# A change to a kernel

A Trainium2 kernel in Tile. Each change is traced through the code before it is run; then its result is given, and at the end why.

## The inputs

From the reference program:

~~~python
kernel_name = 'mk_xattn_ffn_d1_seqx_r4_6da7fd'
~~~

The reference program's inputs, by name, type and shape:

~~~text
x: float32 [16, 256, 512]
ctx_2048: float32 [16, 256, 512]
mask_Bx1x2048_fk1: float32 [16, 1, 512]
L0_xattn_Wq: float32 [256, 256]
L0_xattn_bq: float32 [256]
L0_xattn_Wk: float32 [256, 256]
L0_xattn_bk: float32 [256]
L0_xattn_Wv: float32 [256, 256]
L0_xattn_bv: float32 [256]
L0_ffn_lut: float32 [16]
L0_ffn_gate_idx: int32 [1376, 512]
L0_ffn_up_idx: int32 [1376, 512]
L0_ffn_down_idx: int32 [512, 1376]
~~~

## The kernel

This version passes the check below.

~~~python
from collections import defaultdict
from contextlib import ExitStack
import concourse.bass as bass
import concourse.tile as tile
from concourse import mybir
from concourse.masks import make_identity
from concourse._compat import with_exitstack
F32 = mybir.dt.float32
I32 = mybir.dt.int32
AF = mybir.ActivationFunctionType
ALU = mybir.AluOpType
AX = mybir.AxisListType
PSUM = bass.MemoryType.PSUM
DRAM = bass.MemoryType.DRAM
@with_exitstack
def kernel_body(
    ctx: ExitStack,
    tc: tile.TileContext,
    x: bass.AP,
    src: bass.AP,
    mask: bass.AP,
    wqT: bass.AP,
    bq: bass.AP,
    wkT: bass.AP,
    bk: bass.AP,
    wvT: bass.AP,
    bv: bass.AP,
    lut: bass.AP,
    gate_idxT: bass.AP,
    up_idxT: bass.AP,
    down_idxT: bass.AP,
    out: bass.AP,
):
    nc = tc.nc
    P = 128
    B, C, T = x.shape
    HEADS, D = 16, 16
    LUT = lut.shape[0]
    INTER = gate_idxT.shape[1]
    NEG = 1.0e6
    EPS = 1e-5
    QK = 0.25
    NCH = T // P
    NCC = C // P
    NK = B * NCC
    NU = 2 * NK
    NH = T // P
    NO = (INTER + P - 1) // P
    AHEAD = 7
    NSTEP = NCH * NU
    PIECE = INTER // 4
    ctx.enter_context(tc.manual_schedule())
    cpool = ctx.enter_context(tc.tile_pool(name="const", bufs=1))
    wpool = ctx.enter_context(tc.tile_pool(name="ffnw", bufs=1))
    rpool = ctx.enter_context(tc.tile_pool(name="res", bufs=2))
    xpool = ctx.enter_context(tc.tile_pool(name="xT", bufs=3))
    dpool = ctx.enter_context(tc.tile_pool(name="dram", bufs=1, space=DRAM))
    ps_a = ctx.enter_context(tc.tile_pool(name="ps_a", bufs=2, space=PSUM))
    ps_b = ctx.enter_context(tc.tile_pool(name="ps_b", bufs=4, space=PSUM))
    ident = cpool.tile([P, P], F32, tag="ident", name="ident")
    make_identity(nc, ident)
    eps = cpool.tile([P, 1], F32, tag="eps", name="eps")
    nc.vector.memset(eps, EPS)
    lut_b = cpool.tile([P, LUT], F32, tag="lut", name="lut_b")
    lut_x = cpool.tile([P, LUT // 2], I32, tag="lutx", name="lut_x")
    wg = wpool.tile([P, NH, INTER], F32, tag="wg", name="wg")
    wu = wpool.tile([P, NH, INTER], F32, tag="wu", name="wu")
    x2_d = [dpool.tile([P, T], F32, tag=f"x2_{k}", name=f"x2_{k}") for k in range(NK)]
    def row_stats(pool, mv, xt, name):
        st = pool.tile([P, 6], F32, tag="bn", name=f"bn_{name}")
        nc.vector.bn_stats(st, xt)
        nc.vector.bn_aggr(mv, st)
    def row_rstd(mv, rstd, nmr):
        nc.scalar.activation(rstd, mv[:, :, 1], AF.Sqrt, bias=eps)
        nc.vector.reciprocal(rstd, rstd)
        nc.vector.scalar_tensor_tensor(nmr, mv[:, :, 0], -1.0, rstd, ALU.mult, ALU.mult)
    lut_i = lut_b.bitcast(I32)
    def look_up(pool, dst, it, name):
        rows, n = it.shape
        v = nc.vector
        def new(tag):
            return pool.tile([P, n], I32, tag=tag, name=f"{tag}_{name}")[:rows]
        m, ops = [], []
        def low():
            m.append(new("b0"))
            v.tensor_scalar(m[0], it, 31, 31, ALU.logical_shift_left, ALU.arith_shift_right)
        def bit(i):
            m.append(new(f"b{i}"))
            v.tensor_scalar(m[i], it, 1 << i, None, ALU.bitwise_and)
        ops.append(low)
        for i in range(1, 4):
            ops.append(lambda i=i: bit(i))
        d = dst.bitcast(I32)
        got = {}
        def leaf(k, to):
            a, c = lut_x[:rows, k : k + 1], lut_i[:rows, 2 * k : 2 * k + 1]
            v.tensor_scalar(to, m[0], a, c, ALU.bitwise_and, ALU.bitwise_xor)
            got[k] = to
        def join(level, k, k2):
            v.copy_predicated(got[k], m[level], got[k2])
        ops.append(lambda: leaf(0, d))
        ops.append(lambda: leaf(1, new("ta")))
        ops.append(lambda: join(1, 0, 1))
        ops.append(lambda: leaf(2, new("tb")))
        ops.append(lambda: leaf(3, new("ta")))
        ops.append(lambda: join(1, 2, 3))
        ops.append(lambda: join(2, 0, 2))
        ops.append(lambda: leaf(4, new("tb")))
        ops.append(lambda: leaf(5, new("ta")))
        ops.append(lambda: join(1, 4, 5))
        ops.append(lambda: leaf(6, new("tc")))
        ops.append(lambda: leaf(7, new("ta")))
        ops.append(lambda: join(1, 6, 7))
        ops.append(lambda: join(2, 4, 6))
        ops.append(lambda: join(3, 0, 4))
        return ops
    xTs = {}
    def load_x2(pool, n, t):
        xt = pool.tile([P, T], F32, tag="x2", name=f"x2_{n}_{t}", bufs=4)
        nc.sync.dma_start(xt, x2_d[4 * n + t])
        return xt
    def prep_stats(pool, n):
        mv = pool.tile([P, 4, 2], F32, tag="mv", name=f"mv_{n}")
        rstd = pool.tile([P, 4], F32, tag="rs", name=f"rs_{n}")
        nmr = pool.tile([P, 4], F32, tag="nr", name=f"nr_{n}")
        xts = [load_x2(pool, n, t) for t in range(4)]
        for t in range(4):
            row_stats(pool, mv[:, t, :], xts[t], f"f{n}_{t}")
        row_rstd(mv, rstd, nmr)
        xTs[n] = xpool.tile([P, NH, 4 * P], F32, tag="xT", name=f"xT_{n}")
        xns = {}
        def norm(t):
            xns[t] = pool.tile([P, T], F32, tag="xn2", name=f"xn2_{n}_{t}", bufs=2)
            nc.vector.tensor_scalar(
                xns[t], xts[t], rstd[:, t : t + 1], nmr[:, t : t + 1], ALU.mult, ALU.add
            )
        def turn(t):
            pt = ps_b.tile([P, 512], F32, tag="b", name=f"pt_{n}_{t}")
            xn = xns.pop(t)
            for h in range(NH):
                nc.tensor.transpose(
                    pt[:, h * P : (h + 1) * P], xn[:, h * P : (h + 1) * P], ident
                )
            nc.scalar.copy(
                xTs[n][:, :, t * P : (t + 1) * P], pt.rearrange("p (h r) -> p h r", r=P)
            )
        return norm, turn
    with ExitStack() as att:
        ac = att.enter_context(tc.tile_pool(name="att_const", bufs=1))
        p1 = att.enter_context(tc.tile_pool(name="att1", bufs=1))
        p2 = att.enter_context(tc.tile_pool(name="att2", bufs=2))
        pp = att.enter_context(tc.tile_pool(name="att_p", bufs=3))
        lp = att.enter_context(tc.tile_pool(name="lookup", bufs=1))
        wq = ac.tile([P, NCC, C], F32, tag="wq", name="wq")
        wk = ac.tile([P, NCC, C], F32, tag="wk", name="wk")
        wv = ac.tile([P, NCC, C], F32, tag="wv", name="wv")
        bvb = ac.tile([P, C], F32, tag="bvb", name="bvb")
        rows = ac.tile([B * NCH + 2 * NCC, P], F32, tag="rows", name="rows")
        cols = ac.tile([P, B * NCH + 2 * NCC], F32, tag="cols", name="cols")
        bqc = cols[:, B * NCH : B * NCH + NCC]
        bkc = cols[:, B * NCH + NCC : B * NCH + 2 * NCC]
        mrows = ac.tile([P, T], F32, tag="mrows", name="mrows")
        mq16, mk16 = mrows[0:B], mrows[32 : 32 + B]
        zeros, ones = mrows[64:80], mrows[96:104]
        mcomp = ac.tile([P, B, 32], F32, tag="mcomp", name="mcomp")
        mv1 = ac.tile([P, NK, 2], F32, tag="mv1", name="mv1")
        rstd1 = ac.tile([P, NK], F32, tag="rstd1", name="rstd1")
        nmr1 = ac.tile([P, NK], F32, tag="nmr1", name="nmr1")
        qps = [ac.tile([P, T], F32, tag=f"qp{i}", name=f"qp{i}") for i in range(4)]
        kps = [ac.tile([P, T], F32, tag=f"kp{i}", name=f"kp{i}") for i in range(4)]
        vas = [ac.tile([P, NCH, HEADS, 32], F32, tag=f"va{i}", name=f"va{i}") for i in range(2)]
        qds = [dpool.tile([8, 32, T], F32, tag=f"qd{i}", name=f"qd{i}") for i in range(2)]
        kds = [dpool.tile([8, 32, T], F32, tag=f"kd{i}", name=f"kd{i}") for i in range(2)]
        def eight(row):
            return row.rearrange("p (o t) -> p o t", o=1).to_broadcast([1, 8, T])
        def stats1(b):
            for o in range(NCC):
                xs = rpool.tile([P, T], F32, tag="x2", name=f"xs_{b}_{o}", bufs=4)
                nc.sync.dma_start(xs, x[b, o * P : (o + 1) * P, :])
                row_stats(p2, mv1[:, b * NCC + o, :], xs, f"a{b}_{o}")
        def rstd1_of(lo, hi):
            at = slice(lo * NCC, hi * NCC)
            row_rstd(mv1[:, at, :], rstd1[:, at], nmr1[:, at])
        inp = {}
        def load_b(b):
            xn = p2.tile([P, NCC, T], F32, tag="xn", name=f"xn_{b}")
            nc.sync.dma_start(xn, x[b].rearrange("(o p) t -> p o t", p=P))
            cx = p2.tile([P, NCC, T], F32, tag="ctx", name=f"ctx_{b}")
            nc.sync.dma_start(cx, src[b].rearrange("(o p) t -> p o t", p=P))
            mb = p2.tile([P, T], F32, tag="mb", name=f"mb_{b}")
            nc.sync.dma_start(mb, mask[b, 0].partition_broadcast(P))
            inp[b] = (cx, xn, mb)
        def norm1(b, eng):
            xn = inp[b][1]
            for o in range(NCC):
                i = b * NCC + o
                eng.tensor_scalar(
                    xn[:, o, :], xn[:, o, :], rstd1[:, i : i + 1], nmr1[:, i : i + 1],
                    ALU.mult, ALU.add,
                )
        nc.gpsimd.memset(zeros, 0.0)
        nc.gpsimd.memset(ones, 1.0)
        nc.gpsimd.dma_start(
            rows[0 : B * NCH], mask.rearrange("b o (c p) -> (b o c) p", p=P)
        )
        for i, w in enumerate((bq, bk)):
            at = B * NCH + NCC * i
            nc.gpsimd.dma_start(rows[at : at + NCC], w.rearrange("(o p) -> o p", p=P))
        nc.gpsimd.dma_start(mq16, mask[:, 0, :])
        nc.gpsimd.dma_start(mk16, mask[:, 0, :])
        load_b(0)
        nc.sync.dma_start(wk, wkT.rearrange("(o p) n -> p o n", p=P))
        nc.sync.dma_start(wq, wqT.rearrange("(o p) n -> p o n", p=P))
        for i in range(2):
            for d in (qds[i], kds[i]):
                nc.sync.dma_start(
                    d[:, 16:32, :].rearrange("h r t -> r h t"),
                    zeros.rearrange("r (o t) -> r o t", o=1).to_broadcast([16, 8, T]),
                )
            nc.sync.dma_start(kds[i][:, 17, :], ones)
        nc.sync.dma_start(wv, wvT.rearrange("(o p) n -> p o n", p=P))
        nc.sync.dma_start(bvb, bv.partition_broadcast(P))
        nc.sync.dma_start(lut_b, lut.partition_broadcast(P))
        for t in vas:
            nc.gpsimd.memset(t, 1.0)
        for h in range(8):
            nc.gpsimd.dma_start(
                mcomp[16 * h : 16 * (h + 1)], mask[:, 0, :].rearrange("b (a f) -> a b f", f=32)
            )
        for o in range(NCC):
            row_stats(p2, mv1[:, o, :], inp[0][1][:, o, :], f"a0_{o}")
        rstd1_of(0, 1)
        norm1(0, nc.vector)
        nc.vector.tensor_scalar(mq16, mq16, NEG, None, ALU.mult)
        nc.vector.tensor_scalar(mk16, mk16, -1.0, None, ALU.add)
        pc = ps_b.tile([P, 512], F32, tag="b", name="pcols")
        n = B * NCH + 2 * NCC
        nc.tensor.transpose(pc[:, :n], rows, ident[:n, :n])
        nc.vector.tensor_copy(cols, pc[:, :n])
        nc.vector.tensor_scalar(bqc, bqc, QK, None, ALU.mult)
        def lut_diff():
            pairs = lut_i.rearrange("p (k two) -> p two k", two=2)
            nc.vector.tensor_tensor(lut_x, pairs[:, 0], pairs[:, 1], ALU.bitwise_xor)
        nat = {}
        def project(k, which):
            b, oc = divmod(k, NCC)
            cx, xn, mb = inp[b]
            w, src_t = (wk, cx) if which == "k" else (wq, xn)
            ps = ps_b.tile([P, 512], F32, tag="b", name=f"p{which}_{k}")
            for o in range(NCC):
                nc.tensor.matmul(
                    ps, w[:, o, oc * P : (oc + 1) * P], src_t[:, o, :],
                    start=(o == 0), stop=(o == NCC - 1),
                )
            t = p1.tile([P, T], F32, tag=f"nat{which}", name=f"nat{which}_{k}")
            if which == "k":
                nc.scalar.activation(t, ps, AF.Identity, bias=bkc[:, oc : oc + 1])
            else:
                nc.scalar.activation(t, ps, AF.Identity, bias=bqc[:, oc : oc + 1], scale=QK)
            nc.gpsimd.tensor_tensor(t, t, mb, ALU.mult)
            nat[which, k] = t
        def send(k, which):
            b = k // NCC
            d, m16 = (kds, mk16) if which == "k" else (qds, mq16)
            nc.sync.dma_start(d[k % 2][:, 16, :], eight(m16[b : b + 1]))
            nc.sync.dma_start(d[k % 2][:, 0:16, :], nat.pop((which, k)))
        def fetch(k, e):
            i = 2 * (k % 2) + e
            for d, tiles in ((kds, kps), (qds, qps)):
                nc.sync.dma_start(tiles[i], d[k % 2].rearrange("(j e) r t -> e j r t", e=2)[e])
        def project_v(k, i):
            b, half = divmod(k, 2)
            cx = inp[b][0]
            c = 2 * half + i
            ps = ps_b.tile([P, 512], F32, tag="b", name=f"pv_{b}_{c}")
            for o in range(NCC):
                nc.tensor.matmul(
                    ps[:, :C], cx[:, o, c * P : (c + 1) * P], wv[:, o, :],
                    start=(o == 0), stop=(o == NCC - 1),
                )
            vt = p2.tile([P, C], F32, tag="vt", name=f"vt_{b}_{c}")
            nc.scalar.copy(vt, ps[:, :C])
            nc.gpsimd.tensor_tensor(vt, vt, bvb, ALU.add)
            v4 = vt.rearrange("p (h e d) -> p e h d", e=2, d=D)
            a4 = vas[b % 2][:, c].rearrange("p (h e) d -> p e h d", e=2)
            m = cols[:, b * NCH + c : b * NCH + c + 1]
            for e in range(2):
                nc.gpsimd.tensor_scalar(
                    a4[:, e, :, 16 * e : 16 * e + 16], v4[:, e], m, None, ALU.mult
                )
        nms, pts, us = {}, {}, {}
        def scores(sa, sb):
            ua, ca = divmod(sa, NCH) if sa is not None else (None, None)
            ub, cb = divmod(sb, NCH) if sb is not None else (None, None)
            if ca == 0:
                nms[ua] = p2.tile([P, 4, NCH], F32, tag="nm", name=f"nm_{ua}")
            if sb is not None:
                pts[sb] = pp.tile([P, 4, T], F32, tag="pt", name=f"pt_{ub}_{cb}")
            pairs = []
            for half in range(2):
                pa = None
                pbs = {}
                if sa is not None:
                    pa = ps_a.tile([P, 2, 512], F32, tag="a", name=f"pa_{ua}_{ca}_{half}")
                for jj in range(2):
                    if sa is not None:
                        j = 2 * half + jj
                        at = slice(32 * j, 32 * j + 32)
                        nc.tensor.matmul(
                            pa[:, jj, :], qps[ua % 4][at, ca * P : (ca + 1) * P],
                            kps[ua % 4][at, :], start=True, stop=True,
                        )
                    if sb is not None:
                        j = 2 * (1 - half) + jj
                        at = slice(32 * j, 32 * j + 32)
                        pb = ps_b.tile([P, 512], F32, tag="b", name=f"pb_{ub}_{cb}_{j}")
                        nc.tensor.matmul(
                            pb, kps[ub % 4][at, cb * P : (cb + 1) * P],
                            qps[ub % 4][at, :], start=True, stop=True,
                        )
                        pbs[j] = pb
                pairs.append((half, pa, pbs))
            for half, pa, pbs in pairs:
                if pa is not None:
                    nc.vector.tensor_reduce(
                        nms[ua][:, 2 * half : 2 * half + 2, ca], pa, AX.X, ALU.max, negate=True
                    )
                for j, pb in pbs.items():
                    nc.scalar.activation(pts[sb][:, j, :], pb, AF.Exp)
        def turn_max(u):
            ps = ps_b.tile([P, 512], F32, tag="b", name=f"pmx_{u}")
            nm = nms.pop(u).rearrange("p j c -> p (j c)")
            nc.tensor.transpose(ps[: 4 * NCH, :P], nm, ident)
            mx = p2.tile([4 * NCH, P], F32, tag="mx", name=f"mx_{u}")
            nc.scalar.copy(mx, ps[: 4 * NCH, :P])
            nc.sync.dma_start(
                qps[u % 4][17 : P : 32, :].rearrange("j (c t) -> j c t", t=P), mx
            )
        def apply_v(u, half):
            k, e = divmod(u, 2)
            b, oc = divmod(k, NCC)
            ps = ps_b.tile([P, 512], F32, tag="b", name=f"pv_{u}_{half}")
            for i in range(2):
                c = 2 * half + i
                pt = pts.pop(NCH * u + c)
                for j in range(4):
                    nc.tensor.matmul(
                        ps[32 * j : 32 * j + 32, :], vas[b % 2][:, c, 8 * oc + 2 * j + e, :],
                        pt[:, j, :], start=(i == 0), stop=(i == 1),
                    )
            us[u, half] = rpool.tile([P, T], F32, tag=f"us{half}", name=f"us_{u}_{half}", bufs=3 - 2 * half)
            nc.scalar.copy(us[u, half], ps)
        dens, rbs = {}, {}
        def add_halves(u):
            a, b = us[u, 0], us.pop((u, 1))
            nc.gpsimd.tensor_tensor(a, a, b, ALU.add)
        def take_sums(k, e):
            if e == 0:
                dens[k] = p2.tile([P, 32], F32, tag="den", name=f"den_{k}")
            s = us[2 * k + e, 0][16 * (1 - e) : P : 32, :]
            nc.sync.dma_start(
                dens[k][64 * e : 64 * e + 64, :], s.rearrange("j (a f) -> j a f", f=32)
            )
        def merge(k):
            a, b = us[2 * k, 0], us.pop((2 * k + 1, 0))
            for j in range(4):
                at = slice(32 * j + 16, 32 * j + 32)
                nc.sync.dma_start(a[at, :], b[at, :])
        def invert(k):
            d = dens[k]
            nc.vector.reciprocal(d, d)
            nc.vector.tensor_tensor(d, d, mcomp[:, k // NCC, :], ALU.mult)
        def send_sums(k):
            d = dens.pop(k)
            rd = dpool.tile([8, T], F32, tag=f"rd{k % 2}", name=f"rd_{k}")
            for e in range(2):
                nc.sync.dma_start(
                    rd.rearrange("(j e) t -> e j t", e=2)[e], d[64 * e : 64 * e + 64, :]
                )
            rbs[k] = rd
        def spread_sums(k):
            rb = rpool.tile([P, T], F32, tag="rb", name=f"rb_{k}", bufs=1)
            nc.sync.dma_start(
                rb, rbs[k].rearrange("h (o t) -> h o t", o=1).to_broadcast([8, 16, T])
            )
            b, oc = divmod(k, NCC)
            xr = rpool.tile([P, T], F32, tag="xr", name=f"xr_{k}", bufs=1)
            nc.sync.dma_start(xr, x[b, oc * P : (oc + 1) * P, :])
            rbs[k] = (rb, xr)
        def finish_rows(k):
            rb, xr = rbs.pop(k)
            u = us.pop((2 * k, 0))
            nc.gpsimd.tensor_tensor(u, u, rb, ALU.mult)
            nc.gpsimd.tensor_tensor(u, u, xr, ALU.add)
            nc.sync.dma_start(x2_d[k], u)
        lumps, after = defaultdict(list), defaultdict(list)
        for u in range(NU):
            lumps[4 * u + 2].append(lambda u=u: apply_v(u, 0))
            lumps[4 * u + 4].append(lambda u=u: apply_v(u, 1))
            after[4 * u + 5].append(lambda u=u: add_halves(u))
        for k in range(NK):
            t = 8 * k
            lumps[t - 17].append(lambda k=k: project(k, "k"))
            lumps[t - 13].append(lambda k=k: project(k, "q"))
            lumps[t - 15].append(lambda k=k: project_v(k, 0))
            lumps[t - 11].append(lambda k=k: project_v(k, 1))
            lumps[t - 3].append(lambda k=k: turn_max(2 * k))
            lumps[t + 1].append(lambda k=k: turn_max(2 * k + 1))
            after[t - 15].append(lambda k=k: send(k, "k"))
            after[t - 12].append(lambda k=k: send(k, "q"))
            after[t - 10].append(lambda k=k: fetch(k, 0))
            after[t - 8].append(lambda k=k: fetch(k, 1))
            after[t + 6].append(lambda k=k: take_sums(k, 0))
            after[t + 10].append(lambda k=k: (take_sums(k, 1), merge(k)))
            after[t + 12].append(lambda k=k: invert(k))
            after[t + 13].append(lambda k=k: send_sums(k))
            after[t + 14].append(lambda k=k: spread_sums(k))
            after[t + 16].append(lambda k=k: finish_rows(k))
        for b in range(1, B):
            after[16 * b - 26].append(lambda b=b: load_b(b))
            after[16 * b - 19].append(lambda b=b: norm1(b, nc.gpsimd))
            after[-14 + b if b < 4 else 4 * (b - 4)].append(lambda b=b: stats1(b))
        for lo, hi in ((1, 4), (4, 10), (10, B)):
            s = -10 if lo == 1 else 4 * (hi - 4) - 3
            after[s].append(lambda lo=lo, hi=hi: rstd1_of(lo, hi))
        after[-10].append(lut_diff)
        pieces = [
            (w, idx, h, k)
            for k in range(4)
            for w, idx in ((wg, gate_idxT), (wu, up_idxT))
            for h in range(NH)
        ]
        EARLY = 24
        its = {}
        def load_piece(pool, i):
            w, idx, h, k = pieces[i]
            it = pool.tile([P, PIECE], I32, tag="idx", name=f"idx_{i}", bufs=2)
            nc.sync.dma_start(it, idx[h * P : (h + 1) * P, k * PIECE : (k + 1) * PIECE])
            its[i] = it
        def lookups(pool, lo, hi):
            load_piece(pool, lo)
            for i in range(lo, hi):
                w, idx, h, k = pieces[i]
                ops = look_up(pool, w[:, h, k * PIECE : (k + 1) * PIECE], its.pop(i), f"{i}")
                if i + 1 < hi:
                    load_piece(pool, i + 1)
                for op in ops:
                    op()
                    yield
        early = lookups(lp, 0, EARLY)
        blocks = {}
        for s in range(min(min(after), min(lumps)), NSTEP + 2):
            sa = s + AHEAD if 0 <= s + AHEAD < NSTEP else None
            sb = s if 0 <= s < NSTEP else None
            if sa is not None or sb is not None:
                scores(sa, sb)
            for fn in lumps.pop(s, ()):
                fn()
            for fn in after.pop(s, ()):
                fn()
            if s >= -AHEAD:
                for _ in range(2 if s % 8 else 1):
                    next(early, None)
            if s in (NSTEP - 17, NSTEP - 9):
                n = (s - NSTEP + 17) // 8
                blocks[n] = prep_stats(rpool, n)
            if s >= NSTEP - 16:
                n, t2 = divmod(s - NSTEP + 16, 8)
                if n < 2:
                    if t2 % 2 == 0:
                        blocks[n][0](t2 // 2)
                    else:
                        blocks[n][1](t2 // 2)
        for s in sorted(lumps):
            for fn in lumps[s]:
                fn()
        for s in sorted(after):
            for fn in after[s]:
                fn()
        for _ in early:
            pass
    with ExitStack() as ffn:
        wd_pool = ffn.enter_context(tc.tile_pool(name="wd", bufs=1))
        lp = ffn.enter_context(tc.tile_pool(name="lookup2", bufs=1))
        f1 = ffn.enter_context(tc.tile_pool(name="ffn1", bufs=1))
        wd = wd_pool.tile([P, NO, T], F32, tag="wd", name="wd")
        nblocks = NK // 4
        FIRST = 3
        def rows_of(o):
            return min(P, INTER - o * P)
        def lookups_d():
            for o in range(NO):
                rows = rows_of(o)
                it = lp.tile([P, T], I32, tag="idx", name=f"idx_d{o}", bufs=2)
                nc.sync.dma_start(it[:rows], down_idxT[o * P : o * P + rows, :])
                for op in look_up(lp, wd[:rows, o, :], it[:rows], f"d{o}"):
                    op()
                    yield
        hts = {n: [] for n in range(nblocks)}
        def gate_up(n, o):
            rows = rows_of(o)
            at = slice(o * P, o * P + rows)
            ps = ps_a.tile([P, 2, 512], F32, tag="a", name=f"pgu_{n}_{o}")
            for i, w in enumerate((wg, wu)):
                for h in range(NH):
                    nc.tensor.matmul(
                        ps[:rows, i, :], w[:, h, at], xTs[n][:, h, :],
                        start=(h == 0), stop=(h == NH - 1),
                    )
            sg = rpool.tile([P, 4 * P], F32, tag="us0", name=f"sg_{n}_{o}", bufs=3)
            nc.scalar.activation(sg[:rows], ps[:rows, 0, :], AF.Silu)
            ht = f1.tile([P, 4 * P], F32, tag="ht", name=f"ht_{n}_{o}", bufs=FIRST * NO + 2)
            nc.vector.tensor_tensor(ht[:rows], sg[:rows], ps[:rows, 1, :], ALU.mult)
            hts[n].append((ht, rows))
        def down(n):
            hs = hts.pop(n)
            xrs = []
            for t in range(4):
                xrs.append(f1.tile([P, T], F32, tag="xd", name=f"xd_{n}_{t}", bufs=2))
                nc.sync.dma_start(xrs[t], x2_d[4 * n + t])
                po = ps_b.tile([P, 512], F32, tag="b", name=f"po_{n}_{t}")
                for o, (ht, rows) in enumerate(hs):
                    nc.tensor.matmul(
                        po, ht[:rows, t * P : (t + 1) * P], wd[:rows, o, :],
                        start=(o == 0), stop=(o == NO - 1),
                    )
                ob = rpool.tile([P, T], F32, tag=("rb", "xr")[t % 2], name=f"ob_{n}_{t}", bufs=1)
                nc.vector.tensor_tensor(ob, po, xrs[t], ALU.add)
                b, o = divmod(4 * n + t, NCC)
                nc.sync.dma_start(out[b, o * P : (o + 1) * P, :], ob)
        def preparing(n):
            fn = {}
            def at(i):
                if n >= nblocks:
                    return
                if i == 0:
                    fn["norm"], fn["turn"] = prep_stats(rpool, n)
                elif 1 <= i <= 8:
                    fn["turn" if i % 2 == 0 else "norm"]((i - 1) // 2)
            return at
        late = lookups(lp, EARLY, len(pieces))
        late_d = lookups_d()
        def fill(n):
            for _ in range(n):
                if next(late, 1) == 1:
                    next(late_d, None)
        prep = preparing(2)
        for i in range(9):
            prep(i)
        for o in range(NO):
            for n in range(FIRST):
                gate_up(n, o)
                fill(11)
        for _ in late:
            pass
        for _ in late_d:
            pass
        for n in range(FIRST):
            xTs.pop(n)
        prep = preparing(FIRST)
        for n in range(FIRST):
            down(n)
            for i in range(3 * n, 3 * n + 3):
                prep(i)
        for n in range(FIRST, nblocks):
            prep = preparing(n + 1)
            for o in range(NO):
                gate_up(n, o)
                prep(o)
            xTs.pop(n)
            down(n)
_INS = [
    ("x", False),
    ("ctx_2048", False),
    ("mask_Bx1x2048_fk1", False),
    ("L0_xattn_Wq", True),
    ("L0_xattn_bq", False),
    ("L0_xattn_Wk", True),
    ("L0_xattn_bk", False),
    ("L0_xattn_Wv", True),
    ("L0_xattn_bv", False),
    ("L0_ffn_lut", False),
    ("L0_ffn_gate_idx", True),
    ("L0_ffn_up_idx", True),
    ("L0_ffn_down_idx", True),
]
_OUTS = [((16, 256, 512), "float32")]
def kernel(**inputs):
    import numpy as _np
    import concourse.bacc as _bacc
    import concourse.tile as _tile
    from concourse import mybir as _mybir
    from concourse.bass_utils import run_bass_kernel_spmd as _run
    nc = _bacc.Bacc("TRN2", target_bir_lowering=False, num_devices=1)
    arrays, args = {}, []
    for name, turned in _INS:
        a = _np.asarray(inputs[name])
        a = _np.ascontiguousarray(a.T if turned else a)
        arrays[f"in_{name}_dram"] = a
        args.append(
            nc.dram_tensor(
                f"in_{name}_dram", a.shape, _mybir.dt.from_np(a.dtype), kind="ExternalInput"
            ).ap()
        )
    for i, (shape, dtype) in enumerate(_OUTS):
        dt = _mybir.dt.from_np(_np.dtype(dtype))
        args.append(nc.dram_tensor(f"out_{i}_dram", shape, dt, kind="ExternalOutput").ap())
    with _tile.TileContext(nc) as tc:
        kernel_body(tc, *args)
    r = _run(nc, [arrays], core_ids=[0])
    return r.results[0]["out_0_dram"]
~~~

## The check

Each version is built for the chip and then run in the instruction-level simulator with its race detector on. The run must end, and the outputs must be finite and agree with the reference within bounds. A version can fail by a data race, a semaphore race, a deadlock, NaN or inf, wrong values, a read of memory that it has not written, or a refusal by the build. The simulator fills memory that was never written with NaN and refuses most reads of bytes that still belong to an earlier tile. Tile gives a tile its slot at its first write; tiles of one tag take their slots in the order in which the code first writes them, while other ready work may be reordered; a deadlock over slots is found when the kernel is built.

## Change 1, to the kernel above

~~~diff
--- before.py
+++ after.py
@@ -161,7 +161,7 @@
         bkc = cols[:, B * NCH + NCC : B * NCH + 2 * NCC]
         mrows = ac.tile([P, T], F32, tag="mrows", name="mrows")
         mq16, mk16 = mrows[0:B], mrows[32 : 32 + B]
-        zeros, ones = mrows[64:80], mrows[96:104]
+        ones = mrows[96:104]
         mcomp = ac.tile([P, B, 32], F32, tag="mcomp", name="mcomp")
         mv1 = ac.tile([P, NK, 2], F32, tag="mv1", name="mv1")
         rstd1 = ac.tile([P, NK], F32, tag="rstd1", name="rstd1")
@@ -171,13 +171,16 @@
         vas = [ac.tile([P, NCH, HEADS, 32], F32, tag=f"va{i}", name=f"va{i}") for i in range(2)]
         qds = [dpool.tile([8, 32, T], F32, tag=f"qd{i}", name=f"qd{i}") for i in range(2)]
         kds = [dpool.tile([8, 32, T], F32, tag=f"kd{i}", name=f"kd{i}") for i in range(2)]
-        def eight(row):
-            return row.rearrange("p (o t) -> p o t", o=1).to_broadcast([1, 8, T])
+        def times(row, n):
+            return row.rearrange("p (o t) -> p o t", o=1).to_broadcast([1, n, T])
+        xss = {}
+        def load_xs(b):
+            for o in range(NCC):
+                xss[b, o] = rpool.tile([P, T], F32, tag="x2", name=f"xs_{b}_{o}", bufs=4)
+                nc.sync.dma_start(xss[b, o], x[b, o * P : (o + 1) * P, :])
         def stats1(b):
             for o in range(NCC):
-                xs = rpool.tile([P, T], F32, tag="x2", name=f"xs_{b}_{o}", bufs=4)
-                nc.sync.dma_start(xs, x[b, o * P : (o + 1) * P, :])
-                row_stats(p2, mv1[:, b * NCC + o, :], xs, f"a{b}_{o}")
+                row_stats(p2, mv1[:, b * NCC + o, :], xss.pop((b, o)), f"a{b}_{o}")
         def rstd1_of(lo, hi):
             at = slice(lo * NCC, hi * NCC)
             row_rstd(mv1[:, at, :], rstd1[:, at], nmr1[:, at])
@@ -198,8 +201,9 @@
                     xn[:, o, :], xn[:, o, :], rstd1[:, i : i + 1], nmr1[:, i : i + 1],
                     ALU.mult, ALU.add,
                 )
-        nc.gpsimd.memset(zeros, 0.0)
-        nc.gpsimd.memset(ones, 1.0)
+        load_b(0)
+        nc.sync.dma_start(wk, wkT.rearrange("(o p) n -> p o n", p=P))
+        nc.sync.dma_start(wq, wqT.rearrange("(o p) n -> p o n", p=P))
         nc.gpsimd.dma_start(
             rows[0 : B * NCH], mask.rearrange("b o (c p) -> (b o c) p", p=P)
         )
@@ -208,36 +212,40 @@
             nc.gpsimd.dma_start(rows[at : at + NCC], w.rearrange("(o p) -> o p", p=P))
         nc.gpsimd.dma_start(mq16, mask[:, 0, :])
         nc.gpsimd.dma_start(mk16, mask[:, 0, :])
-        load_b(0)
-        nc.sync.dma_start(wk, wkT.rearrange("(o p) n -> p o n", p=P))
-        nc.sync.dma_start(wq, wqT.rearrange("(o p) n -> p o n", p=P))
-        for i in range(2):
-            for d in (qds[i], kds[i]):
-                nc.sync.dma_start(
-                    d[:, 16:32, :].rearrange("h r t -> r h t"),
-                    zeros.rearrange("r (o t) -> r o t", o=1).to_broadcast([16, 8, T]),
-                )
-            nc.sync.dma_start(kds[i][:, 17, :], ones)
+        nc.gpsimd.dma_start(lut_b, lut.partition_broadcast(P))
+        nc.gpsimd.memset(ones, 1.0)
+        zeros = rpool.tile([P, T], F32, tag="rb", name="zeros", bufs=1)
+        nc.gpsimd.memset(zeros, 0.0)
+        for t in (kps[0], qps[0]):
+            nc.gpsimd.memset(t, 0.0)
+        nc.gpsimd.dma_start(kps[0][17 : P : 32, :], ones[0:4])
         nc.sync.dma_start(wv, wvT.rearrange("(o p) n -> p o n", p=P))
         nc.sync.dma_start(bvb, bv.partition_broadcast(P))
-        nc.sync.dma_start(lut_b, lut.partition_broadcast(P))
+        load_xs(1)
         for t in vas:
             nc.gpsimd.memset(t, 1.0)
-        for h in range(8):
-            nc.gpsimd.dma_start(
-                mcomp[16 * h : 16 * (h + 1)], mask[:, 0, :].rearrange("b (a f) -> a b f", f=32)
-            )
+        def fill_rows():
+            for i in range(2):
+                for d in (kds[i], qds[i]):
+                    nc.gpsimd.dma_start(d[:, 16:32, :], zeros)
+                nc.gpsimd.dma_start(kds[i][:, 17, :], ones)
+        def load_mcomp():
+            for h in range(8):
+                nc.gpsimd.dma_start(
+                    mcomp[16 * h : 16 * (h + 1)],
+                    mask[:, 0, :].rearrange("b (a f) -> a b f", f=32),
+                )
         for o in range(NCC):
             row_stats(p2, mv1[:, o, :], inp[0][1][:, o, :], f"a0_{o}")
         rstd1_of(0, 1)
         norm1(0, nc.vector)
-        nc.vector.tensor_scalar(mq16, mq16, NEG, None, ALU.mult)
-        nc.vector.tensor_scalar(mk16, mk16, -1.0, None, ALU.add)
         pc = ps_b.tile([P, 512], F32, tag="b", name="pcols")
         n = B * NCH + 2 * NCC
         nc.tensor.transpose(pc[:, :n], rows, ident[:n, :n])
         nc.vector.tensor_copy(cols, pc[:, :n])
         nc.vector.tensor_scalar(bqc, bqc, QK, None, ALU.mult)
+        nc.vector.tensor_scalar(mq16, mq16, NEG, None, ALU.mult)
+        nc.vector.tensor_scalar(mk16, mk16, -1.0, None, ALU.add)
         def lut_diff():
             pairs = lut_i.rearrange("p (k two) -> p two k", two=2)
             nc.vector.tensor_tensor(lut_x, pairs[:, 0], pairs[:, 1], ALU.bitwise_xor)
@@ -259,20 +267,27 @@
                 nc.scalar.activation(t, ps, AF.Identity, bias=bqc[:, oc : oc + 1], scale=QK)
             nc.gpsimd.tensor_tensor(t, t, mb, ALU.mult)
             nat[which, k] = t
+        def direct(which):
+            t, m16 = (kps[0], mk16) if which == "k" else (qps[0], mq16)
+            nc.sync.dma_start(t[16 : P : 32, :], times(m16[0:1], 4))
+            for j in range(4):
+                nc.sync.dma_start(
+                    t[32 * j : 32 * j + 16, :], nat[which, 0][32 * j : 32 * j + 16, :]
+                )
         def send(k, which):
             b = k // NCC
             d, m16 = (kds, mk16) if which == "k" else (qds, mq16)
-            nc.sync.dma_start(d[k % 2][:, 16, :], eight(m16[b : b + 1]))
+            nc.sync.dma_start(d[k % 2][:, 16, :], times(m16[b : b + 1], 8))
             nc.sync.dma_start(d[k % 2][:, 0:16, :], nat.pop((which, k)))
         def fetch(k, e):
             i = 2 * (k % 2) + e
             for d, tiles in ((kds, kps), (qds, qps)):
                 nc.sync.dma_start(tiles[i], d[k % 2].rearrange("(j e) r t -> e j r t", e=2)[e])
-        def project_v(k, i):
+        def project_v(k, i, ps=None):
             b, half = divmod(k, 2)
             cx = inp[b][0]
             c = 2 * half + i
-            ps = ps_b.tile([P, 512], F32, tag="b", name=f"pv_{b}_{c}")
+            ps = ps if ps is not None else ps_b.tile([P, 512], F32, tag="b", name=f"pv_{b}_{c}")
             for o in range(NCC):
                 nc.tensor.matmul(
                     ps[:, :C], cx[:, o, c * P : (c + 1) * P], wv[:, o, :],
@@ -329,13 +344,15 @@
                     nc.scalar.activation(pts[sb][:, j, :], pb, AF.Exp)
         def turn_max(u):
             ps = ps_b.tile([P, 512], F32, tag="b", name=f"pmx_{u}")
+            at = slice(C, C + P)
             nm = nms.pop(u).rearrange("p j c -> p (j c)")
-            nc.tensor.transpose(ps[: 4 * NCH, :P], nm, ident)
+            nc.tensor.transpose(ps[: 4 * NCH, at], nm, ident)
             mx = p2.tile([4 * NCH, P], F32, tag="mx", name=f"mx_{u}")
-            nc.scalar.copy(mx, ps[: 4 * NCH, :P])
-            nc.sync.dma_start(
+            nc.scalar.copy(mx, ps[: 4 * NCH, at])
+            nc.scalar.dma_start(
                 qps[u % 4][17 : P : 32, :].rearrange("j (c t) -> j c t", t=P), mx
             )
+            return ps
         def apply_v(u, half):
             k, e = divmod(u, 2)
             b, oc = divmod(k, NCC)
@@ -400,30 +417,47 @@
             after[4 * u + 5].append(lambda u=u: add_halves(u))
         for k in range(NK):
             t = 8 * k
-            lumps[t - 17].append(lambda k=k: project(k, "k"))
-            lumps[t - 13].append(lambda k=k: project(k, "q"))
-            lumps[t - 15].append(lambda k=k: project_v(k, 0))
-            lumps[t - 11].append(lambda k=k: project_v(k, 1))
-            lumps[t - 3].append(lambda k=k: turn_max(2 * k))
-            lumps[t + 1].append(lambda k=k: turn_max(2 * k + 1))
-            after[t - 15].append(lambda k=k: send(k, "k"))
-            after[t - 12].append(lambda k=k: send(k, "q"))
-            after[t - 10].append(lambda k=k: fetch(k, 0))
+            first, second = ("q", "k") if k else ("k", "q")
+            lumps[t - 21].append(lambda k=k, w=first: project(k, w))
+            lumps[t - 17].append(lambda k=k, w=second: project(k, w))
+            after[t - 19].append(lambda k=k, w=first: send(k, w))
+            after[t - 15].append(lambda k=k, w=second: send(k, w))
+            if k:
+                after[t - 12].append(lambda k=k: fetch(k, 0))
+            else:
+                after[t - 21].append(lambda: direct("k"))
+                after[t - 17].append(lambda: direct("q"))
             after[t - 8].append(lambda k=k: fetch(k, 1))
-            after[t + 6].append(lambda k=k: take_sums(k, 0))
-            after[t + 10].append(lambda k=k: (take_sums(k, 1), merge(k)))
-            after[t + 12].append(lambda k=k: invert(k))
-            after[t + 13].append(lambda k=k: send_sums(k))
-            after[t + 14].append(lambda k=k: spread_sums(k))
-            after[t + 16].append(lambda k=k: finish_rows(k))
+            after[t + 7].append(lambda k=k: take_sums(k, 0))
+            after[t + 11].append(lambda k=k: (take_sums(k, 1), merge(k)))
+            after[t + 13].append(lambda k=k: invert(k))
+            after[t + 14].append(lambda k=k: send_sums(k))
+            after[t + 15].append(lambda k=k: spread_sums(k))
+            after[t + 17].append(lambda k=k: finish_rows(k))
+        def turn_and_v(u, k, i):
+            ps = turn_max(u) if u is not None else None
+            if k is not None:
+                project_v(k, i, ps)
+        for s in range(-15, NSTEP - 6, 4):
+            k, i = divmod(s + 15, 8)
+            u = (s + 3) // 4
+            lumps[s].append(
+                lambda u=u if u >= 0 else None, k=k if k < NK else None, i=i // 4: turn_and_v(u, k, i)
+            )
         for b in range(1, B):
-            after[16 * b - 26].append(lambda b=b: load_b(b))
-            after[16 * b - 19].append(lambda b=b: norm1(b, nc.gpsimd))
-            after[-14 + b if b < 4 else 4 * (b - 4)].append(lambda b=b: stats1(b))
-        for lo, hi in ((1, 4), (4, 10), (10, B)):
-            s = -10 if lo == 1 else 4 * (hi - 4) - 3
-            after[s].append(lambda lo=lo, hi=hi: rstd1_of(lo, hi))
-        after[-10].append(lut_diff)
+            after[16 * b - 31].append(lambda b=b: load_b(b))
+            after[16 * b - 25].append(lambda b=b: norm1(b, nc.gpsimd))
+        stats_at = {1: -10}
+        for b in range(2, B):
+            stats_at[b] = 3 * (b - 2) - 6
+            after[stats_at[b] - 3].append(lambda b=b: load_xs(b))
+        for b in range(1, B):
+            after[stats_at[b]].append(lambda b=b: stats1(b))
+        for lo, hi in ((1, 2), (2, 6), (6, B)):
+            after[stats_at[hi - 1] + 1].append(lambda lo=lo, hi=hi: rstd1_of(lo, hi))
+        after[-20].append(fill_rows)
+        after[-9].append(load_mcomp)
+        after[-20].append(lut_diff)
         pieces = [
             (w, idx, h, k)
             for k in range(4)
@@ -438,7 +472,8 @@
             nc.sync.dma_start(it, idx[h * P : (h + 1) * P, k * PIECE : (k + 1) * PIECE])
             its[i] = it
         def lookups(pool, lo, hi):
-            load_piece(pool, lo)
+            if lo not in its:
+                load_piece(pool, lo)
             for i in range(lo, hi):
                 w, idx, h, k = pieces[i]
                 ops = look_up(pool, w[:, h, k * PIECE : (k + 1) * PIECE], its.pop(i), f"{i}")
@@ -448,6 +483,8 @@
                     op()
                     yield
         early = lookups(lp, 0, EARLY)
+        busy = {s for s in stats_at.values()} | {8 * k + 13 for k in range(NK)}
+        load_piece(lp, 0)
         blocks = {}
         for s in range(min(min(after), min(lumps)), NSTEP + 2):
             sa = s + AHEAD if 0 <= s + AHEAD < NSTEP else None
@@ -458,8 +495,11 @@
                 fn()
             for fn in after.pop(s, ()):
                 fn()
-            if s >= -AHEAD:
-                for _ in range(2 if s % 8 else 1):
+            if s == -AHEAD - 1:
+                for _ in range(12):
+                    next(early, None)
+            elif s >= -AHEAD:
+                for _ in range(0 if s in stats_at.values() else 1 if s in busy else 2):
                     next(early, None)
             if s in (NSTEP - 17, NSTEP - 9):
                 n = (s - NSTEP + 17) // 8
~~~

### Trace

**Step 1. The hunks in order.**
- `zeros` leaves `mrows`. It becomes an `rpool` tile of tag `rb`, one slot.
- `stats1` is split into `load_xs` (tag `x2`, four slots) and `stats1`. `eight` becomes `times(row, n)`.
- The prologue puts `load_b(0)`, `wk` and `wq` first, moves the `lut_b` load to the gpsimd queue, memsets `kps[0]` and `qps[0]`, and defers the DRAM row fill and `mcomp` to `fill_rows` and `load_mcomp`.
- `direct` writes `kps[0]`/`qps[0]` from `nat`.
- `project_v` may take a PSUM tile. `turn_max` uses columns 256:384, returns its tile and issues its DMA from scalar.
- The step table moves for `project`, `send`, `fetch`, sums, `load_b`, `norm1`, statistics and `rstd1_of`.
- `lookups` tests `its`; piece 0 is loaded early; the lookup rate changes.

**Step 2. Constants.** T=512, C=256, B=16, so NCH=4, NCC=2, NK=32, NU=64 and NSTEP=256. The smallest key is 8·0−21 = −21, so the loop starts at s=−21.

**Step 3. Are `zeros` and the DRAM rows ready?** `nc.gpsimd.memset(zeros, 0.0)` covers [128,512]. `d[:, 16:32, :]` is [8,16,512], the same 65536 elements in (h r) t order. `fill_rows` runs at −20. `send(0,"k")` writes row 16 and rows 0:16 at −19, and `send(0,"q")` at −15. `kds` row 17 gets ones after the zeros, and Tile orders that overlap. `send(1,"q")` is at 8−19=−11, after the fill of index 1. The `rb` slot is next wanted by `spread_sums(0)` at s=15. No gap here.

**Step 4. Does `direct` fill the rows of unit 0?** `direct("k")` is in `after[-21]`, following `project(0,"k")` in `lumps[-21]`. It reads `nat["k",0]` without popping, and the pop comes in `send` at −19. Partitions 32j..32j+15 hold head 2j, the even heads that `fetch(k,0)` would deliver. Row 16 comes from `mk16[0:1]`, scaled in the prologue; row 17 of `kps[0]` is ones; rows 18:32 are zero from the memset. The q side is done at −17. `scores` first uses unit 0 at s=−7. `qps[0]` row 17 is 0 there, and `turn_max(0)` writes it at −3, before sb=0 at s=0. The layout agrees.

**Step 5. Can the shared PSUM tile lose data?** `turn_and_v` transposes into `ps[:16, 256:384]`, then `project_v` accumulates into `ps[:, :256]`: one bank, disjoint columns. The PSUM page of the Trainium skill says a starting matmul clears only the written-bits of the bank and leaves the data. The transpose is already complete as a value and needs no further accumulation, so the scalar copy reads intact bytes. For s=−15, k=0, i=0, u=−3 gives None. At s=−3, u=0 and k=1, i=1. The last s is 249 with u=63, k=33 → None. All 64 units and 32×2 projections (s up to 237) are covered.

**Step 6. Does the `x2` ring hold?** `load_xs(1)` is in the prologue and `stats1(1)` at −10. `load_xs(2)` is at −9 with stats at −6; `load_xs(3)` at −6 with stats at −3. At most four tiles are live, and `xs_4` at −3 takes the slots freed at −6. The last, b=15, has stats at 33 and load at 30, far before `prep_stats` at 239. The pops match.

**Step 7. Does `norm1(b)` find its statistics?** The reader key is `after[16 * b - 25]`, giving −9, 7, 23, ... The writer key is `after[stats_at[hi - 1] + 1]`:
- (1,2): stats_at[1]+1 = −10+1 = −9.
- (2,6): stats_at[5]+1 = 3+1 = 4.
- (6,16): 33+1 = 34.

For b=2, 4 precedes 7. For b=6, 34 precedes 71. For b=1 both keys are −9, so the append order decides. The `for b in range(1, B)` loop containing `norm1` is executed before the `for lo, hi in ((1, 2), (2, 6), (6, B))` loop. The list `after[-9]` is therefore norm1(1), load_xs(2), rstd1_of(1,2), load_mcomp. `for fn in after.pop(s, ())` runs it in that order.

**Step 8. Does any earlier line write those bytes?** `norm1(1, nc.gpsimd)` reads `rstd1[:, 2:3]`, `nmr1[:, 2:3]`, then columns 3:4. The only writer of these tiles is `row_rstd` through `rstd1_of`. The prologue call `rstd1_of(0, 1)` writes columns 0:2 only. There is no memset of either tile, and they sit in `att_const` with one slot. `stats1(1)` at −10 fills `mv1` but not `rstd1`.

Could Tile move the write ahead? Dependencies follow traced program order: the later write becomes write-after-read on the gpsimd reads and is held behind them. `manual_schedule` gives no edge the other way. Columns 2 and 3 are never-written SBUF when the gpsimd instruction takes them as per-partition scalars.

**Step 9. Consequence.** Unwritten bytes hold NaN in the simulator, so `xn_1` becomes NaN. `project(2,"q")` at 16−21=−5 would carry it on to the scores of batch 1.

**Step 10. Remaining places.** `load_b(1)` is at −15 and `load_b(2)` at 1; the latter reuses batch 0's slots after `project_v(1,1)` at −3. `lut_diff` at −20 precedes the first lookup at −8, and `lut_b` was loaded in the prologue. Piece 0 enters `its` before the generator's first `next`, so `if lo not in its` skips a second load; the late generator starts with 24, which is absent. `invert(0)` at 13 is after `load_mcomp`. `fetch(0,1)` at −8 follows both sends and precedes unit 1 at s=−3. The scalar-issued DMA into row 17 is legal, and Tile supplies its wait.

**Step 11. Weighing.** Only the collision of keys at −9 stands, and it is met on every schedule. The first event should be gpsimd's read of `rstd1[:, 2:3]` and `nmr1[:, 2:3]` before any write. The NaN that follows is its effect, so a report worded as non-finite is the nearest alternative. The forecast is a read of never-written memory.

Verdict before the run: it reads memory that it has not written, or goes out of bounds (chance of passing: 4 in 100).

### Result

The version read memory that it had not written, or went out of bounds.

~~~text
RuntimeError: Attempt to read data for sbuf tensor rstd1_144 (id: 21) accessed memory that's uninitialized
~~~

## Trying a fix

Steps 7 and 8 found it: the message's `rstd1_144` is the `rstd1` tile, whose columns 2:4 `norm1(1, nc.gpsimd)` reads ahead of `rstd1_of(1,2)` in `after[-9]`. The changed key `16 * b - 25` collides; a repair needs a key strictly later than −9.

~~~diff
--- before.py
+++ after.py
@@ -447,5 +447,5 @@
         for b in range(1, B):
             after[16 * b - 31].append(lambda b=b: load_b(b))
-            after[16 * b - 25].append(lambda b=b: norm1(b, nc.gpsimd))
+            after[16 * b - 24].append(lambda b=b: norm1(b, nc.gpsimd))
         stats_at = {1: -10}
         for b in range(2, B):
~~~

`norm1(1)` moves to −8, after `rstd1_of(1,2)` at −9 and before `project(2,"q")` at −5. Later batches keep the margin of three steps; batches 2 and 6 read at 8 and 72, after writes at 4 and 34. No tile or count is added. The remaining risk is a second fault that the early stop hid, such as in the shared PSUM tile or the direct rows; both read as sound. Chance of passing: 90 in 100.

The patched version passed the check.

The patched version passed, so the order at −8 holds in the simulator; it was not run on a chip. The patch cures the fault. It gives up one step of lead: `norm1(b)` now precedes `project(2 * b, "q")` by three steps, not four. Correction: "a repair needs a key strictly later than −9" is too strict; an earlier writer, or `rstd1_of` appended first at −9, would also supply the order.

## Why change 1 failed

The rule comes from the code: within one step `for fn in after.pop(s, ())` runs entries in append order, and a read traced before the only write of its bytes can make that write wait for it, never the reverse.

Before the change the keys themselves kept these lines apart: `rstd1_of` for batches 1 to 3 stood at −10 and `norm1(1)` at −3.

A chip would be harmed too (not run): by the code, batch 1 would be normalized with whatever bytes lay in those columns, giving wrong values.

The trace in hindsight. The forecast was right. Step 7 decided it, by setting both keys at −9 and reading off the append order; step 8 confirmed that no earlier line writes columns 2 and 3. Recounted: key 4 against 7 and 34 against 71, the last `turn_and_v` at 249, the last `project_v` at 237 and `project(2,"q")` at −5 all hold. Step 4 has a slip that bears on nothing: the prologue does not scale `mk16` but adds −1.0 to it; `mq16` is the one that is multiplied. The result settles the alternative of step 11: the checker objected at the read itself, so the NaN of step 9 was never met. The patched version, which differs in one line, passed, so the doubts closed in steps 3 to 6 and 10 showed no fault in the simulator either.

To carry over. When a table of step keys is shifted, compute the writer's and the reader's key for the first trip of each group. The writer's key must not be the later one, and where the two are equal, read off the order in which the entries run: here `lumps` before `after`, and within one list the order of the appends.
